# A change to a kernel

A Trainium2 kernel in raw Bass. Each change is traced through the code before it is run; then its result is given, and at the end why.

## The inputs

From the reference program:

~~~python
kernel_name = 'mk_adaln_d2_jaxref_r8_0a9a56'
~~~

The reference program's inputs, by name, type and shape:

~~~text
L0_attn_x: float32 [4, 512, 128]
L0_attn_Wqkv: float32 [384, 128]
L0_attn_Wout: float32 [128, 128]
L0_attn_bout: float32 [128]
L0_ffn_rms_w: float32 [128]
L0_ffn_gate_w: float32 [8, 128]
L0_ffn_W1: float32 [8, 128, 512]
L0_ffn_b1: float32 [8, 512]
L0_ffn_W2: float32 [8, 512, 128]
L0_ffn_b2: float32 [8, 128]
L0_c: float32 [4, 128]
L0_wmod: float32 [128, 768]
L1_attn_past_states: float32 [2, 1, 256, 128]
L1_attn_Wq: float32 [128, 128]
L1_attn_bq: float32 [128]
L1_attn_Wk: float32 [128, 128]
L1_attn_bk: float32 [128]
L1_attn_Wv: float32 [128, 128]
L1_attn_bv: float32 [128]
L1_attn_Wo: float32 [128, 128]
L1_attn_bo: float32 [128]
L1_attn_Wrq: float32 [128, 128]
L1_attn_brq: float32 [128]
L1_attn_Wrk: float32 [128, 128]
L1_attn_brk: float32 [128]
L1_attn_Wrv: float32 [128, 128]
L1_attn_brv: float32 [128]
L1_attn_Wg: float32 [256, 128]
L1_attn_bg: float32 [128]
L1_ffn_Wg: float32 [128, 8]
L1_ffn_W1: float32 [8, 128, 512]
L1_ffn_W3: float32 [8, 128, 512]
L1_ffn_W2: float32 [8, 512, 128]
L1_c: float32 [4, 128]
L1_wmod: float32 [128, 768]
~~~

## The kernel

This version passes the check below. Parts that the changes do not touch are left out, as marked.

~~~python
from contextlib import ExitStack
import concourse.bass as bass
from concourse import mybir
F32 = mybir.dt.float32
F32R = mybir.dt.float32r
BF16 = mybir.dt.bfloat16
I32 = mybir.dt.int32
U32 = mybir.dt.uint32
ALU = mybir.AluOpType
ACT = mybir.ActivationFunctionType
AX = mybir.AxisListType
NB, NT, D, H, DH = 4, 16, 128, 16, 8
F, E = 512, 8
SCALE = DH ** -0.5
HI = -4096
QKW = 1040
BR = {"qkv": (0, 384), "o0": (384, 128), "o1": (512, 128), "rq": (640, 128), "rkv": (768, 256), "g": (1024, 128)}
NBR = 1152
SLOTS = (NT + E - 1, 2 * NT + E - 1)
def call(method, *args, **kw):
    return method, args, kw
class Queues:
    ENGINES = ("pe", "dve", "act", "pool", "sp")
    def __init__(self, nc, ctx):
        self.nc, self.ctx = nc, ctx
        self.items = {e: [] for e in self.ENGINES}
        self.sems = {e: ctx.enter_context(nc.semaphore("s_" + e)) for e in self.ENGINES}
        self.count = {}
    def put(self, eng, fn, *waits, sig=True):
        if sig:
            self.count[eng] = self.count.get(eng, 0) + 1
        self.items[eng].append((flat(waits), fn, eng if sig else None, 1))
        return (eng, self.count.get(eng, 0))
    def dma(self, eng, sem, fn, *waits):
        if sem not in self.sems:
            self.sems[sem] = self.ctx.enter_context(self.nc.semaphore("d_" + sem))
        self.count[sem] = self.count.get(sem, 0) + 16
        self.items[eng].append((flat(waits), fn, sem, 16))
        return (sem, self.count[sem])
    def now(self, *engs):
        return [(e, self.count[e]) for e in engs if self.count.get(e)]
# ... lines 42 to 57 left out
def flat(waits):
    out = []
    for w in waits:
        if isinstance(w, list):
            out += flat(w)
        elif w is not None:
            out.append(w)
    return out
def drive(*gens):
    play({0: list(gens)}, [])
def play(starts, later):
    active, n = [], 0
    while active or later or any(k >= n for k in starts):
        active += starts.get(n, []) + later
        later.clear()
        for g in list(active):
            try:
                next(g)
            except StopIteration:
                active.remove(g)
        n += 1
def slow(g):
    for _ in g:
        yield
        yield
def program(nc, d):
    with ExitStack() as ctx:
        Q = Queues(nc, ctx)
        base = (nc.sbuf_base + 63) // 64 * 64
        top = [base]
        def at(name, shape, dt, off):
            return nc.alloc_sbuf_tensor_at(name, shape, dt, offset=off)
        def sb(name, shape, dt=F32):
            n = 4 if dt != BF16 else 2
            for s in shape[1:]:
                n *= s
            off = top[0]
            top[0] = (off + n + 63) // 64 * 64
            return at(name, shape, dt, off)
        def ps(name, n):
            return ctx.enter_context(nc.psum_tensor(name, [128, n], F32))
# ... lines 99 to 105 left out
        ones2 = sb("ones2", [2, 128], F32R)
# ... lines 107 to 130 left out
        W2 = sb("W2", [128, E, 4, D])
        wmod = [at(f"wmod{l}", [128, 768], F32, fw0 + 3072 * l) for l in range(2)]
        scb = at("scb", [128, 8, 128], F32, fw0 + 6144)
        maskf = at("maskf", [128, 128], F32, fw0 + 10240)
        brf = at("brf", [2, NBR], F32, fw0 + 10752)
        brh = at("brh", [2, NBR], F32, fw0 + 10752 + 4 * NBR)
        zero = at("zero", [128, 128], F32, fw0 + 10752 + 8 * NBR)
        RKbd = at("RKbd", [128, 4, 4, 512], F32R, fw0)
        att0 = top[0]
        QK = [sb(f"QK{i}", [128, 4, QKW]) for i in range(2)]
# ... lines 141 to 147 left out
        M = [sb(f"M{i}", [128, 4, 4, 2]) for i in range(2)]
        R = sb("R", [128, 4, 4])
# ... lines 150 to 156 left out
        RV = sb("RV", [128, 4, H, 32])
# ... lines 158 to 173 left out
        carry = sb("carry", [128, NT + 1, E])
        cmp = sb("cmp", [128, E, NT])
        tiles = sb("tiles", [128, E])
        cum = sb("cum", [128, E])
        basee = sb("basee", [128, E])
        pick = sb("pick", [128, NT, E])
        posf = sb("posf", [128, NT])
        pos = [sb(f"pos{i}", [128, NT], U32) for i in range(2)]
        ecmp = sb("ecmp", [1, SLOTS[1], E])
        eidf = sb("eidf", [1, SLOTS[1]])
        eid = sb("eid", [1, SLOTS[1]], I32)
        W3 = sb("W3", [128, E, F])
        Xs_off = top[0]
        Xs = sb("Xs", [128, SLOTS[1], D])
        XsT = [sb(f"XsT{i}", [128, 4, 128]) for i in range(3)]
        w1d = [sb(f"w1d{i}", [128, F]) for i in range(2)]
        w3d = [sb(f"w3d{i}", [128, F]) for i in range(2)]
        w2d = [sb(f"w2d{i}", [128, 4, D]) for i in range(2)]
        b1d = [sb(f"b1d{i}", [2, F], F32R) for i in range(2)]
        b2d = [sb(f"b2d{i}", [2, D], F32R) for i in range(2)]
        hbuf = [sb(f"hbuf{i}", [128, 4, 128]) for i in range(2)]
        gbuf = [sb(f"gbuf{i}", [128, 512]) for i in range(2)]
        Yt = [sb(f"Yt{i}", [128, D]) for i in range(4)]
        b1r = sb("b1r", [2, E, F], F32R)
        b2r = sb("b2r", [2, E, D], F32R)
        ffn_end = top[0]
        bf = at("bf", [2, E * F], F32, Xs_off)
        Xs2 = at("Xs2", [2, E * F], F32, Xs_off + 16384)
        G = [at(f"G{i}", [128, NT, D], F32, Xs_off + 8192 * i) for i in range(2)]
        assert ffn_end <= att_end
        Xd = [nc.dram_tensor(f"Xd{l}", (SLOTS[l] * 128, D), F32, kind="Internal").ap() for l in range(2)]
        Yd = [nc.dram_tensor(f"Yd{l}", (SLOTS[l] * 128, D), F32, kind="Internal").ap() for l in range(2)]
        ld = {}
        def load(key, out, src, *w):
            ld[key] = Q.dma("sp", "ld_" + key, call(nc.sync.dma_start, out, src), *w)
        load("c", cT[:, :], d["cT"])
        load("wm0", wmod[0][:, :], d["wmod0"])
        for b in range(NB):
            load(f"x{b}", x[:, 4 * b:4 * b + 4, :], d["x"][b].rearrange("(t p) n -> p t n", p=128))
        load("id", ident[:, :], d["ident"])
        load("mask", maskf[:, :], d["mask"])
        load("wqkv0", wqkv[0][:, :], d["wqkv0"])
        load("wo0", wo[0][:, :], d["wo0"])
# ... lines 217 to 225 left out
        load("wg", wg[:, :, :], d["wg"].rearrange("(c p) n -> p c n", p=128))
        t_ones = Q.put("pool", call(nc.gpsimd.memset, ones2[:, :].bitcast(F32), 1.0))
        t_zero = Q.put("pool", call(nc.gpsimd.memset, zero[:, :], 0.0))
        for l in range(2):
            ld["zero", l] = Q.dma("sp", f"zero{l}", call(
                nc.sync.dma_start, Xd[l].rearrange("(s p) n -> p s n", p=128),
                zero[:, :].unsqueeze(1).broadcast_to([128, SLOTS[l], D])), t_zero)
        def two_rows(out, src, tmp, *w):
            h = Q.put("dve", call(nc.vector.tensor_scalar, tmp.bitcast(I32), src.bitcast(I32), HI, None,
                                  ALU.bitwise_and), ld["cols2"], *w)
            lo = Q.put("dve", call(nc.vector.tensor_tensor, src, src, tmp, ALU.subtract), h)
            lo = Q.put("dve", call(nc.vector.tensor_scalar, src, src, cols2[:, 1:2], None, ALU.mult), lo)
            return Q.put("dve", call(nc.vector.scalar_tensor_tensor, out, tmp, cols2[:, 0:1], src, ALU.mult, ALU.add),
                         lo)
        t_brow = two_rows(brow[:, :], brf[:, :], brh[:, :], ld["brow"])
        t_z = {}
        for i in range(2):
# ... lines 243 to 250 left out
        t_onesm = Q.put("pool", call(nc.gpsimd.memset, onesm, 1.0))
        t_idb = Q.put("dve", call(nc.vector.tensor_copy, identb[:, :], ident[:, :]), ld["id"])
        t_mkb = Q.put("dve", call(nc.vector.tensor_copy, maskb[:, :], maskf[:, :]), ld["mask"])
        S = {"misc": [], "pv": [], "mx": [[], []], "st": [[], []], "E": [[] for _ in range(4)],
             "xh": [], "hT": [], "oT": [], "Ksb": [[], []], "Kbd": [[t_z["kbd", i]] for i in range(3)],
             "Qa": [[], []], "Qb": [[], []], "PVs": [[], []], "M": [[], []], "R": [],
             "QK": [[t_z["qk", i]] for i in range(2)], "V": [[t_z["v", i]] for i in range(2)],
             "Ot": [[] for _ in range(4)], "outs": [[], []], "outT": [[], []], "ei": 0, "mi": 0, "si": 0}
        def pe(fn, *w, sig=False):
            return Q.put("pe", fn, *w, sig=sig)
        def dve(fn, *w):
            return Q.put("dve", fn, *w)
        def act(fn, *w):
            return Q.put("act", fn, *w)
        def pool(fn, *w):
            return Q.put("pool", fn, *w)
        def transposes(src, n, *w):
            for t in range(n):
                tok = pe(call(nc.tensor.transpose, misc[:, t * 128:(t + 1) * 128], src(t), ident[:, :]),
                         S["misc"], ld["id"], *w, sig=(t == n - 1))
            return tok
# ... lines 272 to 309 left out
        def ln_stats(waits, eps):
            tok = []
            for t in range(NT):
                tok.append(dve(call(nc.vector.bn_stats, stats[:, t, :], x[:, t, :]), waits(t)))
            for t in range(NT):
                a = dve(call(nc.vector.bn_aggr, mv[:, t, :], stats[:, t, :]), tok[t], S.get("mv"))
            a = dve(call(nc.vector.tensor_scalar, rstd[:, :, :], mv[:, :, 1:2], eps, None, ALU.add), a)
            a = act(call(nc.scalar.activation, rstd[:, :, :], rstd[:, :, :], ACT.Sqrt), a)
            return dve(call(nc.vector.reciprocal, rstd[:, :, :], rstd[:, :, :]), a)
        def split_q(buf, src, n, waits):
            q = QK[buf]
            def v(o):
                return q[:, 0:n, 0:512].rearrange("p t (h r) -> p t h r", r=32)[:, :, :, o:o + 8]
# ... lines 323 to 353 left out
                def qk(o, t=t):
                    return q[:, t, :].rearrange("p (two n) -> p two n", two=2)[:, :, 0:512] \
                        .rearrange("p two (h r) -> p two h r", r=32)[:, :, :, o:o + 8]
# ... lines 357 to 390 left out
        def qprep(u):
            kind, k, b, g = units[u]
            i, q = u % 2, QK[k % 2]
            tok = transposes(lambda t: q[:, t, g * 128:(g + 1) * 128], 4, S["rdy", k])
            S["qa", u] = act(call(nc.scalar.activation, Qa[i][:, :], misc[:, :], ACT.Copy), tok, S["Qa"][i])
            S["misc"] = [S["qa", u]]
            yield
# ... lines 398 to 433 left out
                def col(c, mc=mc, p=p):
                    return mc[:, :, :, 24 + 2 * p + c]
# ... lines 436 to 469 left out
            def finish(p, tok):
                a = act(call(nc.scalar.activation, PVs[p][:, :], pv[:, :], ACT.Copy), tok, S["PVs"][p])
                S["pv"] = [a]
                later.append(finish2(p, a, p == 1 and rec))
# ... lines 474 to 533 left out
        def all_of(k):
            return [S["o", k, g] for g in range(4)]
        def residual(l, b, src, w, which):
            gm = modB[l][b][:, which * 128:(which + 1) * 128].unsqueeze(1).broadcast_to([128, 4, 128])
            tmp = oT[:, :].rearrange("p (t n) -> p t n", t=4)
            a = dve(call(nc.vector.tensor_tensor, tmp, src.rearrange("p (t n) -> p t n", t=4), gm, ALU.mult),
                    w, t_modB[l][b])
            xx = x[:, 4 * b:4 * b + 4, :]
            return a, dve(call(nc.vector.tensor_tensor, xx, xx, tmp, ALU.add), a)
        def project(lhs, wt, bias, waits):
            for t in range(4):
                sl = slice(t * 128, (t + 1) * 128)
                pe(call(nc.tensor.matmul, misc[:, sl], ones2[:, :], brs[bias], start=True, stop=False),
                   S["misc"], t_ones, t_brow)
                for n, (lt, w) in enumerate(zip(lhs, wt)):
                    tok = pe(call(nc.tensor.matmul, misc[:, sl], lt[:, sl], w, start=False,
                                                                        stop=(n == len(lhs) - 1)),
                             waits, sig=(t == 3 and n == len(lhs) - 1))
            return tok
        def epi0(b, k):
            o = Ot[k % 4]
            tok = transposes(lambda t: o[:, t, :], 4, all_of(k))
            S["Ot"][k % 4] = [tok]
            a = act(call(nc.scalar.activation, oT[:, :], misc[:, :], ACT.Copy), tok, S["oT"])
            S["misc"] = [a]
            yield
            tok = project([oT], [wo[0][:, :]], "o0", [a, ld["wo0"]])
            a, z = residual(0, b, misc[:, :], [tok], 0)
            S["misc"] = [a]
            S["oT"] = [z]
            S["x", b] = z
        def epi_self(b, k, k2):
            o, p = Ot[k % 4], b % 2
            tok = transposes(lambda t: o[:, t, :], 4, all_of(k))
            S["Ot"][k % 4] = [tok]
            a = act(call(nc.scalar.activation, oT[:, :], misc[:, :], ACT.Copy), tok, S["oT"])
            S["misc"] = [a]
            yield
            tok = project([oT], [wo[1][:, :]], "o1", [a, ld["wo1"]])
            S["oT"] = [tok]
            a = act(call(nc.scalar.activation, outs[p][:, :], misc[:, :], ACT.Copy), tok, S["outs"][p])
            S["misc"] = [a]
            yield
            tok = transposes(lambda t: outs[p][:, t * 128:(t + 1) * 128], 4, a)
            a2 = act(call(nc.scalar.activation, outT[p][:, :], misc[:, :], ACT.Copy), tok, S["outT"][p])
            S["misc"] = [a2]
            S["out", b] = [a, a2]
            yield
            tok = project([outT[p]], [wrq[:, :]], "rq", [a2, ld["wrq"]])
            a, r = split_q(k2 % 2, misc[:, :], 4, [tok] + S["QK"][k2 % 2])
            S["misc"] = [a]
            S["QK"][k2 % 2] = list(r)
            S["rdy", k2] = r
        def epi_rec(b, k):
            o, p = Ot[k % 4], b % 2
            tok = transposes(lambda t: o[:, t, :], 4, all_of(k))
            a = act(call(nc.scalar.activation, oT[:, :], misc[:, :], ACT.Copy, scale=0.5), tok, S["oT"])
            S["misc"] = [a]
            yield
            tok = project([outT[p], oT], [wg[:, 0, :], wg[:, 1, :]], "g", [a, S["out", b], ld["wg"]])
            S["outT"][p] = [tok]
            a = act(call(nc.scalar.activation, oT[:, :], misc[:, :], ACT.Tanh, scale=0.5), tok)
            S["misc"] = [a]
            yield
            a = dve(call(nc.vector.tensor_scalar, oT[:, :], oT[:, :], 0.5, 0.5, ALU.mult, ALU.add), a)
            of = o[:, :, :].rearrange("p t n -> p (t n)")
            m = dve(call(nc.vector.scalar_tensor_tensor, of, of, 0.5, outs[p][:, :], ALU.mult, ALU.subtract),
                    all_of(k), S["out", b], tok)
            a = pool(call(nc.gpsimd.tensor_tensor, oT[:, :], oT[:, :], of, ALU.mult), a, m)
            S["Ot"][k % 4] = [a]
            a = pool(call(nc.gpsimd.tensor_tensor, oT[:, :], oT[:, :], outs[p][:, :], ALU.add), a)
            S["outs"][p] = [a]
            yield
# ... lines 607 to 610 left out
        def pipeline(prep):
            starts = {}
            for u in range(len(units)):
                for step, g in ((16 * u + 2, kprep(u)), (16 * u + 6, qprep(u)), (16 * u + 10, front(u)),
                                (16 * u + 32, back(u))):
                    starts.setdefault(step, []).append(g)
            for step, g in prep:
                starts.setdefault(step, []).append(slow(g))
            play(starts, later)
        lnt = ln_stats(lambda t: ld[f"x{t // 4}"], 1e-5)
        units[:] = [("L0", b, b, g) for b in range(NB) for g in range(4)]
        drive(prep_qkv(0, 0, 0, lnt))
        pipeline([(64 * b - 24, prep_qkv(0, b, b, lnt)) for b in range(1, NB)]
                 + [(64 * b + 106, epi0(b, b)) for b in range(NB)])
        def ffn(l):
            every = Q.now("pe", "dve", "act", "pool", "sp")
            ns = SLOTS[l]
            xw = [S["x", b] for b in range(NB)]
            if l == 0:
                t1 = Q.dma("sp", "bf", call(nc.sync.dma_start, bf[:, :], d["b1"]), every)
                t1 = two_rows(b1r[:, :, :].rearrange("p e f -> p (e f)"), bf[:, :], Xs2[:, :], t1)
                t2 = Q.dma("sp", "bf", call(nc.sync.dma_start, bf[:, 0:E * D], d["b2"]), t1)
                t_b = two_rows(b2r[:, :, :].rearrange("p e f -> p (e f)"), bf[:, 0:E * D], Xs2[:, 0:E * D], t2)
                wld = [ld["w1"], ld["w2"], t_b]
            else:
                wld = []
                for key, out, src in (("l1w1", W1[:, :, :], d["L1W1"].rearrange("e p f -> p e f")),
                                      ("l1w3", W3[:, :, :], d["L1W3"].rearrange("e p f -> p e f")),
                                      ("l1w2", W2[:, :, :, :].rearrange("p e c n -> p (e c) n"),
                                       d["L1W2"].rearrange("e (c p) n -> p (e c) n", p=128))):
                    wld.append(Q.dma("sp", "ld_" + key, call(nc.sync.dma_start, out, src), every))
            lnt = ln_stats(lambda t: xw, 1e-5)
            for n in range(NT):
                a = dve(call(nc.vector.tensor_scalar, fh[:, n, :], x[:, n, :], mv[:, n, 0:1], rstd[:, n, :],
                             ALU.subtract, ALU.mult), lnt, every)
            S["mv"] = [a]
            for b in range(NB):
                f4 = fh[:, 4 * b:4 * b + 4, :]
                cb = modB[l][b][:, 384:512].unsqueeze(1).broadcast_to([128, 4, 128])
                sbm = modB[l][b][:, 256:384].unsqueeze(1).broadcast_to([128, 4, 128])
                m = dve(call(nc.vector.tensor_tensor, f4, f4, cb, ALU.mult), a, t_modB[l][b])
                m = dve(call(nc.vector.tensor_tensor, f4, f4, sbm, ALU.add), m)
            a = m
            if l == 0:
                f = None
                for n in range(NT):
                    f = act(call(nc.scalar.activation, fsq[:, :], fh[:, n, :], ACT.Square, accum_out=ms[:, n:n + 1]),
                            a, every, f)
                f = dve(call(nc.vector.tensor_scalar, ms[:, :], ms[:, :], 1.0 / D, 1e-6, ALU.mult, ALU.add), f)
                f = act(call(nc.scalar.activation, ms[:, :], ms[:, :], ACT.Sqrt), f)
                f = dve(call(nc.vector.reciprocal, ms[:, :], ms[:, :]), f)
                for n in range(NT):
                    a = dve(call(nc.vector.tensor_scalar, fh[:, n, :], fh[:, n, :], ms[:, n:n + 1], None, ALU.mult), f)
            for b in range(NB):
                tok = transposes(lambda t, b=b: fh[:, 4 * b + t, :], 4, a)
                dst = xnT[:, b * 512:(b + 1) * 512]
                if l == 0:
                    z = dve(call(nc.vector.tensor_scalar, dst, misc[:, :], rmsw[:, 0:1], None, ALU.mult), tok,
                            ld["rms"])
                else:
                    z = act(call(nc.scalar.activation, dst, misc[:, :], ACT.Copy), tok, every)
                S["misc"] = [z]
            for n in range(NT):
                tok = pe(call(nc.tensor.matmul, misc[:, n * 8:n * 8 + 8], xnT[:, n * 128:(n + 1) * 128],
                              gate_w[l][:, :], start=True, stop=True), z, S["misc"], ld[f"gw{l}"], sig=(n == NT - 1))
            a = dve(call(nc.vector.tensor_copy, lg[:, :, :], misc[:, 0:128].rearrange("p (n e) -> p n e", e=8)), tok)
            S["misc"] = [a]
# ... lines 678 to 683 left out
            def col(t, i):
                return t[:, :, i:i + 1].broadcast_to([128, NT, E])
            top_k = l + 1
            for i in range(top_k):
                c = dve(call(nc.vector.tensor_tensor, hot[i][:, :, :], io, col(ixf, i), ALU.is_equal), g, ld["iotas"])
            if l == 0:
                members = hot[0]
            else:
                members = both
                c = dve(call(nc.vector.tensor_tensor, both[:, :, :], hot[0][:, :, :], hot[1][:, :, :], ALU.add), c)
            flat2 = members[:, :, :].rearrange("p n e -> p (n e)")
            pe(call(nc.tensor.matmul, misc[:, 0:128], tri[:, :], flat2, start=True, stop=True), c, S["misc"], ld["tri"])
            tok = pe(call(nc.tensor.matmul, misc[:, 128:256], onesm, flat2, start=True, stop=True), t_onesm, sig=True)
            a = dve(call(nc.vector.tensor_copy, rank[:, :, :], misc[:, 0:128].rearrange("p (n e) -> p n e", e=E)), tok)
            a = dve(call(nc.vector.tensor_copy, tot[:, :, :], misc[:, 128:256].rearrange("p (n e) -> p n e", e=E)), tok)
            S["misc"] = [a]
            z = dve(call(nc.vector.memset, carry[:, 0, :], 0.0))
            for n in range(NT):
                z = dve(call(nc.vector.tensor_tensor, carry[:, n + 1, :], carry[:, n, :], tot[:, n, :], ALU.add), z, a)
            cnt = carry[:, NT, :].unsqueeze(2).broadcast_to([128, E, NT])
            steps = iotas[:, 8:8 + NT].unsqueeze(1).broadcast_to([128, E, NT])
            z = dve(call(nc.vector.tensor_tensor, cmp[:, :, :], cnt, steps, ALU.is_gt), z)
            z = dve(call(nc.vector.tensor_reduce, tiles[:, :], cmp[:, :, :], AX.X, ALU.add), z)
            z = dve(call(nc.vector.tensor_copy, cum[:, 0:1], tiles[:, 0:1]), z)
            for i in range(1, E):
                z = dve(call(nc.vector.tensor_tensor, cum[:, i:i + 1], cum[:, i - 1:i], tiles[:, i:i + 1], ALU.add), z)
            ecum = z
            z = dve(call(nc.vector.tensor_tensor, basee[:, :], cum[:, :], tiles[:, :], ALU.subtract), z)
            z = dve(call(nc.vector.tensor_scalar, basee[:, :], basee[:, :], 128.0, None, ALU.mult), z)
            z = dve(call(nc.vector.tensor_tensor, rank[:, :, :], rank[:, :, :], carry[:, 0:NT, :], ALU.add), z)
            z = dve(call(nc.vector.tensor_tensor, rank[:, :, :], rank[:, :, :],
                         basee[:, :].unsqueeze(1).broadcast_to([128, NT, E]), ALU.add), z)
            t_pos = []
            for i in range(top_k):
                z = dve(call(nc.vector.tensor_tensor, pick[:, :, :], rank[:, :, :], hot[i][:, :, :], ALU.mult), z)
                z = dve(call(nc.vector.tensor_reduce, posf[:, :], pick[:, :, :], AX.X, ALU.add), z)
                z = dve(call(nc.vector.tensor_copy, pos[i][:, :], posf[:, :]), z)
                t_pos.append(z)
            scat = []
            for n in range(NT):
                for i in range(top_k):
                    scat.append(Q.dma("pool", f"scat{l}", call(
                        nc.gpsimd.indirect_dma_start, Xd[l], bass.IndirectOffsetOnAxis(pos[i][:, n:n + 1], 0),
                        fh[:, n, :], None), t_pos[i], ld["zero", l]))
            xl = []
            half = (ns + 1) // 2
            for h0, h1 in ((0, half), (half, ns)):
                xl.append(Q.dma("sp", f"xs{l}{h0}", call(
                    nc.sync.dma_start, Xs[:, h0:h1, :],
                    Xd[l].rearrange("(s p) n -> p s n", p=128)[:, h0:h1, :]), scat[-1], wld[-1] if l == 0 else None,
                    every))
            ej = iotas[0:1, 24:24 + ns].unsqueeze(2).broadcast_to([1, ns, E])
            cu = cum[0:1, :].unsqueeze(1).broadcast_to([1, ns, E])
            z = dve(call(nc.vector.tensor_tensor, ecmp[:, 0:ns, :], ej, cu, ALU.is_ge), ecum)
            z = dve(call(nc.vector.tensor_reduce, eidf[:, 0:ns], ecmp[:, 0:ns, :], AX.X, ALU.add), z)
            z = dve(call(nc.vector.tensor_scalar, eidf[:, 0:ns], eidf[:, 0:ns], float(E - 1), None, ALU.min), z)
            t_eid = dve(call(nc.vector.tensor_copy, eid[:, 0:ns], eidf[:, 0:ns]), z)
            if l == 0:
                h = dve(call(nc.vector.tensor_tensor, ex[:, :, :], lg[:, :, :], col(mx8, 0), ALU.subtract))
                h = act(call(nc.scalar.activation, ex[:, :, :], ex[:, :, :], ACT.Exp), h)
                h = dve(call(nc.vector.tensor_reduce, wts[0][:, :], ex[:, :, :], AX.X, ALU.add), h)
                t_w = dve(call(nc.vector.reciprocal, wts[0][:, :], wts[0][:, :]), h)
            else:
                h = dve(call(nc.vector.tensor_tensor, wts[1][:, :], mx8[:, :, 1], mx8[:, :, 0], ALU.subtract))
                h = act(call(nc.scalar.activation, wts[1][:, :], wts[1][:, :], ACT.Exp), h)
                h = dve(call(nc.vector.tensor_scalar, wts[0][:, :], wts[1][:, :], 1.0, None, ALU.add), h)
                h = dve(call(nc.vector.reciprocal, wts[0][:, :], wts[0][:, :]), h)
                t_w = dve(call(nc.vector.tensor_tensor, wts[1][:, :], wts[1][:, :], wts[0][:, :], ALU.mult), h)
            def expert_copies(j):
                i = j % 2
                v = nc.vector.value_load(eid[0:1, j:j + 1], min_val=0, max_val=E - 1)
                e1 = bass.ds(v, 1)
                nc.vector.tensor_copy(w1d[i][:, :], W1[:, e1, :].rearrange("p o f -> p (o f)"))
                if l == 0:
                    nc.vector.tensor_copy(b1d[i][:, :], b1r[:, e1, :].rearrange("p o f -> p (o f)"))
                    nc.vector.tensor_copy(b2d[i][:, :], b2r[:, e1, :].rearrange("p o f -> p (o f)"))
                else:
                    nc.vector.tensor_copy(w3d[i][:, :], W3[:, e1, :].rearrange("p o f -> p (o f)"))
                return nc.vector.tensor_copy(w2d[i][:, :, :].rearrange("p c n -> p (c n)"),
                                             W2[:, e1, :, :].rearrange("p o c n -> p (o c n)"))
            hb = [st[0][:, 0:512], st[0][:, 512:1024], st[1][:, 0:512], st[1][:, 512:1024]]
            hfree = [S["st"][0], S["st"][0], S["st"][1], S["st"][1]]
            yfree = [S["mx"][0], S["mx"][1]]
            wfree, xfree = [[], []], [[], [], []]
            hbfree, gfree, ytfree = [[], []], [[], []], [[] for _ in range(4)]
            t_wd, t_x, t_h, ydma = {}, {}, {}, []
            def get_weights(j):
                t_wd[j] = dve(call(expert_copies, j), t_eid, wld, wfree[j % 2], every)
            def get_x(q):
                m = min(4, ns - 4 * q)
                tok = transposes(lambda t: Xs[:, 4 * q + t, :], m, xl)
                dst = XsT[q % 3][:, 0:m, :].rearrange("p s n -> p (s n)")
                if l == 0:
                    a = dve(call(nc.vector.tensor_scalar, dst, misc[:, 0:128 * m], rmsw[:, 0:1], None, ALU.mult),
                            tok, xfree[q % 3], every)
                else:
                    a = dve(call(nc.vector.tensor_copy, dst, misc[:, 0:128 * m]), tok, xfree[q % 3], every)
                S["misc"] = [a]
                t_x[q] = a
            def hidden(j):
                i = j % 2
                xt = XsT[(j // 4) % 3][:, j % 4, :]
                bk = (2 * i, 2 * i + 1) if l else (j % 4,)
                ws = [t_wd[j], t_x[j // 4]]
                for s_, w in zip(bk, (w1d[i], w3d[i])):
                    for f in range(4):
                        fs = slice(f * 128, (f + 1) * 128)
                        if l == 0:
                            pe(call(nc.tensor.matmul, hb[s_][:, fs], b1d[i][:, fs], ones2[:, :], start=True,
                                    stop=False), ws, hfree[s_], t_ones)
                        tok = pe(call(nc.tensor.matmul, hb[s_][:, fs], w[:, fs], xt, start=(l == 1), stop=True),
                                 ws, hfree[s_], sig=(f == 3))
                ho = hbuf[i][:, :, :].rearrange("p f n -> p (f n)")
                if l == 0:
                    a = act(call(nc.scalar.activation, ho, hb[bk[0]], ACT.Silu), tok, hbfree[i], every)
                    hfree[bk[0]] = [a]
                else:
                    a = act(call(nc.scalar.activation, gbuf[i][:, :], hb[bk[0]], ACT.Silu), tok, gfree[i], every)
                    hfree[bk[0]] = [a]
                    a = dve(call(nc.vector.tensor_tensor, ho, hb[bk[1]], gbuf[i][:, :], ALU.mult), a, hbfree[i])
                    hfree[bk[1]] = [a]
                    gfree[i] = [a]
                t_h[j] = a
                if j % 4 == 3:
                    xfree[(j // 4) % 3] = [tok]
            def output(j):
                i = j % 2
                y = mx[i][:, 0:128]
                if l == 0:
                    pe(call(nc.tensor.matmul, y, ones2[:, :], b2d[i][:, :], start=True, stop=False), t_wd[j], yfree[i])
                for f in range(4):
                    tok = pe(call(nc.tensor.matmul, y, hbuf[i][:, f, :], w2d[i][:, f, :], start=(l == 1 and f == 0),
                                  stop=(f == 3)), t_h[j], yfree[i], sig=(f == 3))
                hbfree[i] = [tok]
                wfree[i] = [tok]
                a = act(call(nc.scalar.activation, Yt[j % 4][:, :], y, ACT.Copy), tok, ytfree[j % 4], every)
                yfree[i] = [a]
                t = Q.dma("sp", f"y{l}{j % 4}", call(nc.sync.dma_start, Yd[l][j * 128:(j + 1) * 128, :],
                                                     Yt[j % 4][:, :]), a)
                ytfree[j % 4] = [t]
                ydma.append(t)
            get_weights(0)
            get_x(0)
            get_weights(1)
            get_x(1)
            for j in range(ns):
                hidden(j)
                if j:
                    output(j - 1)
                    if j + 1 < ns:
                        get_weights(j + 1)
                if j % 4 == 2 and 4 * (j // 4 + 2) < ns:
                    get_x(j // 4 + 2)
            output(ns - 1)
            S["st"] = [hfree[0] + hfree[1], hfree[2] + hfree[3]]
            S["mx"] = yfree
            for b in range(NB):
                gt = []
                for n in range(4 * b, 4 * b + 4):
                    for i in range(top_k):
                        gt.append(Q.dma("pool", f"gath{l}{b}", call(
                            nc.gpsimd.indirect_dma_start, G[i][:, n, :], None, Yd[l],
                            bass.IndirectOffsetOnAxis(pos[i][:, n:n + 1], 0)), ydma[-4:], t_x[(ns - 1) // 4]))
                gs = [G[i][:, 4 * b:4 * b + 4, :] for i in range(top_k)]
                for i in range(top_k):
                    wb = wts[i][:, 4 * b:4 * b + 4].unsqueeze(2).broadcast_to([128, 4, D])
                    a = dve(call(nc.vector.tensor_tensor, gs[i], gs[i], wb, ALU.mult), gt[-1], t_w)
                if top_k == 2:
                    a = dve(call(nc.vector.tensor_tensor, gs[0], gs[0], gs[1], ALU.add), a)
                gm = modB[l][b][:, 128:256].unsqueeze(1).broadcast_to([128, 4, 128])
                xx = x[:, 4 * b:4 * b + 4, :]
                a = dve(call(nc.vector.tensor_tensor, gs[0], gs[0], gm, ALU.mult), a)
                S["x", b] = dve(call(nc.vector.tensor_tensor, xx, xx, gs[0], ALU.add), a)
        ffn(0)
        every = Q.now("pe", "dve", "act", "pool", "sp")
        for i in range(2):
            a = pool(call(nc.gpsimd.memset, QK[i][:, :, :], 0.0), every)
            S["QK"][i] = [pool(call(nc.gpsimd.memset,
                QK[i][:, :, 512:1024].rearrange("p t (h r) -> p t h r", r=32)[:, :, :, 24:26], -1.0), a)]
            a = pool(call(nc.gpsimd.memset, Va[i][:, :, :, :], 0.0), every)
            S["V"][i] = [pool(call(nc.gpsimd.memset, Va[i][:, :, :, 8:9], 1.0), a)]
        for i in range(3):
            S["Kbd"][i] = [pool(call(nc.gpsimd.memset, Kbd[i][:, :, :].bitcast(F32), 0.0), every)]
        a = pool(call(nc.gpsimd.memset, RV[:, :, :, :], 0.0), every)
        t_rv = pool(call(nc.gpsimd.memset, RV[:, :, :, 8:9], 1.0), a)
        t_rk0 = pool(call(nc.gpsimd.memset, RKbd[:, :, :, :].bitcast(F32), 0.0), every)
        for key in ("xh", "hT", "oT", "R"):
            S[key] = list(every)
        for key in ("Ksb", "Qa", "Qb", "PVs", "M", "outs", "outT"):
            S[key] = [list(every), list(every)]
        S["E"] = [list(every) for _ in range(4)]
        S["Ot"] = [list(every) for _ in range(4)]
        for k in [k for k in S if isinstance(k, tuple) and k[0] in ("rdy", "kbd", "qb", "o")]:
            del S[k]
        tp = Q.dma("sp", "past", call(nc.sync.dma_start,
            xh[:, :].rearrange("p (s n) -> p s n", s=4),
            d["past"].rearrange("q o (c p) n -> p (q o c) n", p=128)), every)
        tok = transposes(lambda t: xh[:, t * 128:(t + 1) * 128], 4, tp)
        S["xh"] = [tok]
        a = act(call(nc.scalar.activation, hT[:, :], misc[:, :], ACT.Copy), tok, S["hT"])
        S["misc"] = [a]
        kq = QK[1]
        k4 = kq[:, :, 512:1024].rearrange("p t (h r) -> p t h r", r=32)
        for t in range(4):
            pe(call(nc.tensor.matmul, misc[:, 0:256], ones2[:, :], brs["rkv"], start=True, stop=False),
               S["misc"], t_ones, t_brow)
            tok = pe(call(nc.tensor.matmul, misc[:, 0:256], hT[:, t * 128:(t + 1) * 128], wrkv[:, :], start=False,
                                             stop=True), a, ld["wrkv"], sig=True)
            s = misc[:, 0:128].rearrange("p (h r) -> p h r", r=8)
            h = dve(call(nc.vector.tensor_scalar, k4[:, t, :, 8:16].bitcast(I32), s.bitcast(I32), HI, None,
# ... lines 894 to 903 left out
        for g in range(4):
# ... lines 905 to 908 left out
            for j in range(4):
                r = slice(32 * j, 32 * j + 32)
                t = Q.dma("sp", f"rkbd{i}", call(nc.sync.dma_start,
                    RKbd[r, g, j, :].bitcast(F32), Ksb[i][r, :].bitcast(F32)),
                          a, t_rk0)
# ... lines 914 to 924 left out
        for k, (kind, b) in enumerate(seq):
            if k:
                prep.append((64 * k - 20, epi_self(b, where["self", b], k)) if kind == "rec" else
                            (64 * k - 24, prep_qkv(1, b, k, lnt)))
            if kind == "rec":
# ... lines 930 to 932 left out
        tok = None
        for b in range(NB):
            tok = Q.dma("sp", "out", call(nc.sync.dma_start,
                d["out"][b].rearrange("(t p) n -> p t n", p=128), x[:, 4 * b:4 * b + 4, :]), S["x", b])
        Q.items["sp"].append(([tok], None, None, 0))
        block = ctx.enter_context(nc.Block())
        @block.sync
        def _(e):
            Q.emit("sp", e)
        @block.gpsimd
        def _(e):
            Q.emit("pool", e)
        @block.scalar
        def _(e):
            Q.emit("act", e)
        @block.tensor
        def _(e):
            Q.emit("pe", e)
        @block.vector
        def _(e):
            Q.emit("dve", e)
def kernel(**inputs):
    import numpy as np
    import concourse.bacc as bacc
    from concourse.bass_utils import run_bass_kernel_spmd as run
    a = {k: np.ascontiguousarray(v) for k, v in inputs.items()}
    def order(w):
        return np.ascontiguousarray(np.concatenate([w[:, 128 * i:128 * i + 128] for i in (0, 1, 2, 5, 3, 4)], axis=1))
    q = np.arange(128)
    arrays = {
        "x": a["L0_attn_x"],
        "cT": np.concatenate([a["L0_c"].T, a["L1_c"].T], axis=1),
        "wmod0": order(a["L0_wmod"]),
        "wmod1": order(a["L1_wmod"]),
        "ident": np.eye(128, dtype=np.float32),
        "mask": np.where(q[None, :] > q[:, None], -1e30, 0.0).astype(np.float32),
        "tri": np.triu(np.ones((128, 128), np.float32), 1),
        "iotas": np.tile(np.concatenate([np.arange(8), 128 * np.arange(16), np.arange(40)]).astype(np.float32), (128, 1)),
        "cols2": np.eye(2, dtype=np.float32),
        "brow": np.tile(np.concatenate([a["L1_attn_bq"], a["L1_attn_bk"], a["L1_attn_bv"], a["L0_attn_bout"],
                                        a["L1_attn_bo"], a["L1_attn_brq"], a["L1_attn_brk"], a["L1_attn_brv"],
                                        a["L1_attn_bg"]]), (2, 1)),
        "b1": np.tile(a["L0_ffn_b1"].reshape(1, -1), (2, 1)),
        "b2": np.tile(a["L0_ffn_b2"].reshape(1, -1), (2, 1)),
        "wqkv0": a["L0_attn_Wqkv"].T,
        "wo0": a["L0_attn_Wout"].T,
        "gatew0": a["L0_ffn_gate_w"].T,
        "rmsw": a["L0_ffn_rms_w"][:, None],
        "L0W1": a["L0_ffn_W1"],
        "L0W2": a["L0_ffn_W2"],
        "past": a["L1_attn_past_states"],
        "wqkv1": np.concatenate([a["L1_attn_Wq"], a["L1_attn_Wk"], a["L1_attn_Wv"]], axis=1),
        "wo1": a["L1_attn_Wo"],
        "wrq": a["L1_attn_Wrq"],
        "wrkv": np.concatenate([a["L1_attn_Wrk"], a["L1_attn_Wrv"]], axis=1),
        "wg": a["L1_attn_Wg"],
        "gatew1": a["L1_ffn_Wg"],
        "L1W1": a["L1_ffn_W1"],
        "L1W3": a["L1_ffn_W3"],
        "L1W2": a["L1_ffn_W2"],
    }
    nc = bacc.Bacc("TRN2", target_bir_lowering=False, num_devices=1)
    host, aps = {}, {}
    for name, v in arrays.items():
        host["in_" + name] = np.ascontiguousarray(v)
        aps[name] = nc.dram_tensor("in_" + name, v.shape, mybir.dt.from_np(v.dtype), kind="ExternalInput").ap()
    aps["out"] = nc.dram_tensor("out_0", (4, 512, 128), mybir.dt.float32, kind="ExternalOutput").ap()
# ... lines 1000 to 1003 left out
~~~

## The check

Each version is built for the chip and then run in the instruction-level simulator with its race detector on. The run must end, and the outputs must be finite and agree with the reference within bounds. A version can fail by a data race, a semaphore race, a deadlock, NaN or inf, wrong values, a read of memory that it has not written, or a refusal by the build. The simulator fills memory that was never written with NaN and refuses most reads of bytes that still belong to an earlier tile.

## Change 1, to the kernel above

~~~diff
--- before.py
+++ after.py
@@ -16,6 +16,7 @@
 QKW = 1040
 BR = {"qkv": (0, 384), "o0": (384, 128), "o1": (512, 128), "rq": (640, 128), "rkv": (768, 256), "g": (1024, 128)}
 NBR = 1152
+NW = 4
 SLOTS = (NT + E - 1, 2 * NT + E - 1)
 def call(method, *args, **kw):
     return method, args, kw
@@ -186,19 +187,17 @@
         Xs_off = top[0]
         Xs = sb("Xs", [128, SLOTS[1], D])
         XsT = [sb(f"XsT{i}", [128, 4, 128]) for i in range(3)]
-        w1d = [sb(f"w1d{i}", [128, F]) for i in range(2)]
-        w3d = [sb(f"w3d{i}", [128, F]) for i in range(2)]
-        w2d = [sb(f"w2d{i}", [128, 4, D]) for i in range(2)]
-        b1d = [sb(f"b1d{i}", [2, F], F32R) for i in range(2)]
-        b2d = [sb(f"b2d{i}", [2, D], F32R) for i in range(2)]
-        hbuf = [sb(f"hbuf{i}", [128, 4, 128]) for i in range(2)]
+        w1d = [sb(f"w1d{i}", [128, F]) for i in range(NW)]
+        w3d = [sb(f"w3d{i}", [128, F]) for i in range(NW)]
+        w2d = [sb(f"w2d{i}", [128, 4, D]) for i in range(NW)]
+        b1d = [sb(f"b1d{i}", [128, 4]) for i in range(NW)]
+        b2d = [sb(f"b2d{i}", [128, D]) for i in range(NW)]
+        hbuf = [sb(f"hbuf{i}", [128, 4, 128]) for i in range(3)]
         gbuf = [sb(f"gbuf{i}", [128, 512]) for i in range(2)]
         Yt = [sb(f"Yt{i}", [128, D]) for i in range(4)]
-        b1r = sb("b1r", [2, E, F], F32R)
-        b2r = sb("b2r", [2, E, D], F32R)
+        b1s = sb("b1s", [128, E, 4])
+        b2s = sb("b2s", [128, E, D])
         ffn_end = top[0]
-        bf = at("bf", [2, E * F], F32, Xs_off)
-        Xs2 = at("Xs2", [2, E * F], F32, Xs_off + 16384)
         G = [at(f"G{i}", [128, NT, D], F32, Xs_off + 8192 * i) for i in range(2)]
         assert ffn_end <= att_end
         Xd = [nc.dram_tensor(f"Xd{l}", (SLOTS[l] * 128, D), F32, kind="Internal").ap() for l in range(2)]
@@ -627,11 +626,11 @@
             ns = SLOTS[l]
             xw = [S["x", b] for b in range(NB)]
             if l == 0:
-                t1 = Q.dma("sp", "bf", call(nc.sync.dma_start, bf[:, :], d["b1"]), every)
-                t1 = two_rows(b1r[:, :, :].rearrange("p e f -> p (e f)"), bf[:, :], Xs2[:, :], t1)
-                t2 = Q.dma("sp", "bf", call(nc.sync.dma_start, bf[:, 0:E * D], d["b2"]), t1)
-                t_b = two_rows(b2r[:, :, :].rearrange("p e f -> p (e f)"), bf[:, 0:E * D], Xs2[:, 0:E * D], t2)
-                wld = [ld["w1"], ld["w2"], t_b]
+                wld = [ld["w1"], ld["w2"],
+                       Q.dma("sp", "b1", call(nc.sync.dma_start, b1s[:, :, :].rearrange("p e c -> p (e c)"), d["b1"]),
+                             every),
+                       Q.dma("sp", "b2", call(nc.sync.dma_start, b2s[:, :, :].rearrange("p e n -> p (e n)"), d["b2"]),
+                             every)]
             else:
                 wld = []
                 for key, out, src in (("l1w1", W1[:, :, :], d["L1W1"].rearrange("e p f -> p e f")),
@@ -730,7 +729,7 @@
             for h0, h1 in ((0, half), (half, ns)):
                 xl.append(Q.dma("sp", f"xs{l}{h0}", call(
                     nc.sync.dma_start, Xs[:, h0:h1, :],
-                    Xd[l].rearrange("(s p) n -> p s n", p=128)[:, h0:h1, :]), scat[-1], wld[-1] if l == 0 else None,
+                    Xd[l].rearrange("(s p) n -> p s n", p=128)[:, h0:h1, :]), scat[-1],
                     every))
             ej = iotas[0:1, 24:24 + ns].unsqueeze(2).broadcast_to([1, ns, E])
             cu = cum[0:1, :].unsqueeze(1).broadcast_to([1, ns, E])
@@ -750,13 +749,13 @@
                 h = dve(call(nc.vector.reciprocal, wts[0][:, :], wts[0][:, :]), h)
                 t_w = dve(call(nc.vector.tensor_tensor, wts[1][:, :], wts[1][:, :], wts[0][:, :], ALU.mult), h)
             def expert_copies(j):
-                i = j % 2
+                i = j % NW
                 v = nc.vector.value_load(eid[0:1, j:j + 1], min_val=0, max_val=E - 1)
                 e1 = bass.ds(v, 1)
                 nc.vector.tensor_copy(w1d[i][:, :], W1[:, e1, :].rearrange("p o f -> p (o f)"))
                 if l == 0:
-                    nc.vector.tensor_copy(b1d[i][:, :], b1r[:, e1, :].rearrange("p o f -> p (o f)"))
-                    nc.vector.tensor_copy(b2d[i][:, :], b2r[:, e1, :].rearrange("p o f -> p (o f)"))
+                    nc.vector.tensor_copy(b1d[i][:, :], b1s[:, e1, :].rearrange("p o f -> p (o f)"))
+                    nc.vector.tensor_copy(b2d[i][:, :], b2s[:, e1, :].rearrange("p o f -> p (o f)"))
                 else:
                     nc.vector.tensor_copy(w3d[i][:, :], W3[:, e1, :].rearrange("p o f -> p (o f)"))
                 return nc.vector.tensor_copy(w2d[i][:, :, :].rearrange("p c n -> p (c n)"),
@@ -764,11 +763,11 @@
             hb = [st[0][:, 0:512], st[0][:, 512:1024], st[1][:, 0:512], st[1][:, 512:1024]]
             hfree = [S["st"][0], S["st"][0], S["st"][1], S["st"][1]]
             yfree = [S["mx"][0], S["mx"][1]]
-            wfree, xfree = [[], []], [[], [], []]
-            hbfree, gfree, ytfree = [[], []], [[], []], [[] for _ in range(4)]
+            wfree, xfree = [[] for _ in range(NW)], [[], [], []]
+            hbfree, gfree, ytfree = [[], [], []], [[], []], [[] for _ in range(4)]
             t_wd, t_x, t_h, ydma = {}, {}, {}, []
             def get_weights(j):
-                t_wd[j] = dve(call(expert_copies, j), t_eid, wld, wfree[j % 2], every)
+                t_wd[j] = dve(call(expert_copies, j), t_eid, wld, wfree[j % NW], every)
             def get_x(q):
                 m = min(4, ns - 4 * q)
                 tok = transposes(lambda t: Xs[:, 4 * q + t, :], m, xl)
@@ -785,22 +784,22 @@
                 xt = XsT[(j // 4) % 3][:, j % 4, :]
                 bk = (2 * i, 2 * i + 1) if l else (j % 4,)
                 ws = [t_wd[j], t_x[j // 4]]
-                for s_, w in zip(bk, (w1d[i], w3d[i])):
+                for s_, w in zip(bk, (w1d[j % NW], w3d[j % NW])):
                     for f in range(4):
                         fs = slice(f * 128, (f + 1) * 128)
-                        if l == 0:
-                            pe(call(nc.tensor.matmul, hb[s_][:, fs], b1d[i][:, fs], ones2[:, :], start=True,
-                                    stop=False), ws, hfree[s_], t_ones)
-                        tok = pe(call(nc.tensor.matmul, hb[s_][:, fs], w[:, fs], xt, start=(l == 1), stop=True),
+                        tok = pe(call(nc.tensor.matmul, hb[s_][:, fs], w[:, fs], xt, start=True, stop=True),
                                  ws, hfree[s_], sig=(f == 3))
-                ho = hbuf[i][:, :, :].rearrange("p f n -> p (f n)")
+                ho = hbuf[j % 3]
                 if l == 0:
-                    a = act(call(nc.scalar.activation, ho, hb[bk[0]], ACT.Silu), tok, hbfree[i], every)
+                    for f in range(4):
+                        a = act(call(nc.scalar.activation, ho[:, f, :], hb[bk[0]][:, f * 128:(f + 1) * 128], ACT.Silu,
+                                     bias=b1d[j % NW][:, f:f + 1]), tok, hbfree[j % 3], every)
                     hfree[bk[0]] = [a]
                 else:
                     a = act(call(nc.scalar.activation, gbuf[i][:, :], hb[bk[0]], ACT.Silu), tok, gfree[i], every)
                     hfree[bk[0]] = [a]
-                    a = dve(call(nc.vector.tensor_tensor, ho, hb[bk[1]], gbuf[i][:, :], ALU.mult), a, hbfree[i])
+                    a = dve(call(nc.vector.tensor_tensor, ho[:, :, :].rearrange("p f n -> p (f n)"), hb[bk[1]],
+                                 gbuf[i][:, :], ALU.mult), a, hbfree[j % 3])
                     hfree[bk[1]] = [a]
                     gfree[i] = [a]
                 t_h[j] = a
@@ -809,32 +808,36 @@
             def output(j):
                 i = j % 2
                 y = mx[i][:, 0:128]
+                for f in range(4):
+                    tok = pe(call(nc.tensor.matmul, y, hbuf[j % 3][:, f, :], w2d[j % NW][:, f, :], start=(f == 0),
+                                  stop=(f == 3)), t_h[j], yfree[i], sig=(f == 3))
+                hbfree[j % 3] = [tok]
                 if l == 0:
-                    pe(call(nc.tensor.matmul, y, ones2[:, :], b2d[i][:, :], start=True, stop=False), t_wd[j], yfree[i])
-                for f in range(4):
-                    tok = pe(call(nc.tensor.matmul, y, hbuf[i][:, f, :], w2d[i][:, f, :], start=(l == 1 and f == 0),
-                                  stop=(f == 3)), t_h[j], yfree[i], sig=(f == 3))
-                hbfree[i] = [tok]
-                wfree[i] = [tok]
-                a = act(call(nc.scalar.activation, Yt[j % 4][:, :], y, ACT.Copy), tok, ytfree[j % 4], every)
+                    a = dve(call(nc.vector.tensor_tensor, Yt[j % 4][:, :], y, b2d[j % NW][:, :], ALU.add), tok,
+                            ytfree[j % 4], every)
+                    wfree[j % NW] = [a]
+                else:
+                    a = act(call(nc.scalar.activation, Yt[j % 4][:, :], y, ACT.Copy), tok, ytfree[j % 4], every)
+                    wfree[j % NW] = [tok]
                 yfree[i] = [a]
                 t = Q.dma("sp", f"y{l}{j % 4}", call(nc.sync.dma_start, Yd[l][j * 128:(j + 1) * 128, :],
                                                      Yt[j % 4][:, :]), a)
                 ytfree[j % 4] = [t]
                 ydma.append(t)
-            get_weights(0)
-            get_x(0)
-            get_weights(1)
-            get_x(1)
-            for j in range(ns):
-                hidden(j)
-                if j:
-                    output(j - 1)
-                    if j + 1 < ns:
-                        get_weights(j + 1)
+            for q in range(2):
+                get_x(q)
+            for j in range(2):
+                get_weights(j)
+            lag = 2
+            for j in range(ns + lag):
+                if j + 2 < ns:
+                    get_weights(j + 2)
+                if j < ns:
+                    hidden(j)
                 if j % 4 == 2 and 4 * (j // 4 + 2) < ns:
                     get_x(j // 4 + 2)
-            output(ns - 1)
+                if j >= lag:
+                    output(j - lag)
             S["st"] = [hfree[0] + hfree[1], hfree[2] + hfree[3]]
             S["mx"] = yfree
             for b in range(NB):
@@ -972,8 +975,8 @@
         "brow": np.tile(np.concatenate([a["L1_attn_bq"], a["L1_attn_bk"], a["L1_attn_bv"], a["L0_attn_bout"],
                                         a["L1_attn_bo"], a["L1_attn_brq"], a["L1_attn_brk"], a["L1_attn_brv"],
                                         a["L1_attn_bg"]]), (2, 1)),
-        "b1": np.tile(a["L0_ffn_b1"].reshape(1, -1), (2, 1)),
-        "b2": np.tile(a["L0_ffn_b2"].reshape(1, -1), (2, 1)),
+        "b1": a["L0_ffn_b1"].reshape(8, 4, 128).transpose(2, 0, 1).reshape(128, 32),
+        "b2": np.tile(a["L0_ffn_b2"].reshape(1, -1), (128, 1)),
         "wqkv0": a["L0_attn_Wqkv"].T,
         "wo0": a["L0_attn_Wout"].T,
         "gatew0": a["L0_ffn_gate_w"].T,
~~~

### Trace

1. The hunks, in order.
 - `NW = 4` is added.
 - w1d, w3d, w2d go from 2 to 4 slots. b1d becomes four [128,4] F32, b2d four [128,D] F32, and hbuf three. b1r/b2r become b1s [128,E,4] and b2s [128,E,D]. bf and Xs2 (aliases of Xs) go.
 - ffn(0): the two_rows chain is replaced by two DMAs, on semaphores "b1" and "b2".
 - The Xs loads lose the wait on `wld[-1]`.
 - expert_copies: slot `j % NW`, with biases from b1s/b2s.
 - wfree has NW lists, hbfree three; get_weights waits on `wfree[j % NW]`.
 - hidden: bias matmuls go, start=True, hbuf[j % 3], four Silu calls with a bias in layer 0.
 - output: bias matmul goes; in layer 0 a DVE add of b2d evacuates y; wfree is set per branch.
 - The driving loop: prefetch of j + 2 first, then hidden(j), get_x, output(j - 2).
 - Host arrays b1 and b2 get new layouts.

2. Space. Per-partition growth: w1d, w3d and w2d add 4096 bytes each (12288); hbuf adds 2048; b2d goes from 1024 to 2048 (+1024). b1d goes from 4096 to 4 × 64 = 256 (-3840). b1r to b1s is 16384 to 128 (-16256). b2r to b2s is 4096 to 4096. The net is -4736, so `assert ffn_end <= att_end` is easier to meet than before. G ends at Xs_off + 16384, inside the 39 × 512 = 19968 bytes of Xs.

3. Are the bias bytes right? Host b1 is `reshape(8, 4, 128).transpose(2, 0, 1)`, so element [p, 4e + c] is b1[e, 128c + p]. hidden leaves feature 128f + p on partition p in columns f*128 onward, and `bias=b1d[j % NW][:, f:f + 1]` is a [128,1] operand. The Trainium skill says an ACTIVATE computes func(scale * in + bias) and takes such a pointer operand. b2 is tiled over 128 partitions, and y has tokens on partitions, so the DVE add takes one PSUM and one SBUF input of shape [128,128]. Legal and of the right layout.

4. Are b1s and b2s written before the copies? Both DMAs wait on `every`, and get_weights waits on `wld`, which holds both tokens. Each semaphore carries one DMA of 16. Closed for the first read.

5. Does the Xs load miss something with `wld[-1]` gone? That wait guarded bf and Xs2, which lay on Xs. Both are gone, and the load still waits on `scat[-1]` and `every`. Closed by the removal of the aliases.

6. Do the matmul start flags still hold? In layer 0, each 128-column part of hb gets a single matmul with start=True and stop=True, so nothing accumulates across parts; in output the four matmuls into y start at f == 0. The bank is private to that j until the evacuation: `hfree[bk[0]] = [a]` holds the last of the four Silu calls, in order on ACT. Closed.

7. hbuf, three slots with lag 2. hidden(3) uses slot 0 and waits on hbfree[0]. output(0) is emitted at trip j = 2, before hidden(3) at trip 3, so the token is there: `hbfree[j % 3] = [tok]`. At a middle trip, hidden(10) uses slot 1, last read by output(7) at trip 9. Closed.

8. Weight slots, four of them, with the prefetch at the head of the trip. Is the reader of a slot already recorded when the slot is overwritten? The first trips by hand:
 - Before the loop: get_weights(0) slot 0, get_weights(1) slot 1, all wfree lists empty.
 - j = 0: get_weights(2) slot 2, hidden(0). No output.
 - j = 1: get_weights(3) slot 3, hidden(1). No output.
 - j = 2: get_weights(4) slot 4 % 4 = 0, with `wfree[j % NW]` still `[]`; then hidden(2), get_x(2), and only then `output(j - lag)`, which is output(0).

 So output(0) reads `w2d[j % NW]` = w2d[0], yet the copy for j = 4 into w2d[0] was queued before it and received no token from it. `wfree[j % NW] = [a]` for slot 0 is first set at the end of trip 2.

9. Does some other wait order them? get_weights(4) waits on t_eid, wld, an empty list and `every`. All of these come before the slot loop. On the DVE queue in layer 0 the entries between include get_x(0), get_x(1) and get_weights 0 to 3; none waits on a hidden matmul or on a Silu. In the other direction, output(0) waits on `t_h[j]` (ACT for j = 0) and yfree[0]. On PE before it stand hidden(2), which waits on t_wd[2], t_x[0] and hfree, and get_x(2), which waits on S["misc"] from get_x(1) and on xl. None is as late as t_wd[4]. So the DVE write of w2d[0] and the PE read of w2d[0] have no order.

10. The same copy also overwrites w1d[0] and b1d[0]. Those are read by hidden(0) on PE and by its Silu calls on ACT. The DVE copy for j = 4 waits for neither, so these pairs are unordered as well on that side. Engines are independent processors that meet only through semaphores, as the Trainium skill's architecture overview states, so queue positions on different engines give no order here.

11. A middle trip, j = 10: get_weights(12) takes slot 0, whose current owner is 8. output(8) is emitted at the end of trip 10. wfree[0] then holds output(4)'s token, one round stale. The fault repeats through the last prefetch, j = ns - 3 = 20 in layer 0: get_weights(22) takes slot 2, owned by 18, whose output comes later in that trip. Layer 1 behaves alike with w3d in place of the biases.

12. Values too: in layer 0 the add of `b2d[j % NW][:, :]` for j = 0 sits on the DVE queue after the copies for j = 4, so it reads the bias of slot 4's expert. Whenever the experts of slots 0 and 4 differ, the result is wrong. That is a consequence seen at the comparison, after the run.

13. Remaining places. Yt in layer 0 is written by DVE after `ytfree[j % 4]`, and its store waits on that token. XsT: get_x(2) at trip 2 takes slot 2, unused; get_x(3) at trip 6 takes slot 0, released by hidden(3). The gathers wait on `ydma[-4:]`, the last four stores on four separate semaphores. No wait forms a cycle, since every token is made earlier in the program.

14. Weighing. The lag of 2 and a prefetch distance of 2 put the overwrite of a slot ahead of its reader's release in the same trip. The unordered accesses to w1d, b1d and w2d exist on every schedule from get_weights(4) in layer 0; wrong values would follow only at the end. The forecast is a data race, reported first on the four-slot weight buffers.

Verdict before the run: it fails with a data race (chance of passing: 3 in 100).

### Result

The version failed with a data race.

~~~text
RaceCondition: Single-core race (core 0)
WRITE(w1d0_163) without proper synchronization with prior op READ(w1d0_163) which is PE instruction #1679, but this WRITE is only synchronized with PE instructions through #1678.
Prior Instruction I-4847 :  PE Matmult wait:S[s_dve]>=667 out=[dt.float32@st0_set:[[1024, 128], [1, 128]]] in=[dt.float32@XsT0_160_set:[[512, 128], [1, 128]], dt.float32@w1d0_163_set:[[512, 128], [1, 128]]] start_tensor_calc=True stop_tensor_calc=True tile_size=(128, 128) tile_position=(0, 0) 
Current Instruction I-10367 : DVE TensorCopy out=[dt.float32@w1d0_163_set:[[512, 128], [1, 512]]] in=[dt.float32@W1_85_set:R[DVE_tmp_10372][[4096, 128], [1, 512]]] 
~~~

## Trying a fix

Steps 8 and 10 found it. DVE I-10367 is the copy of `get_weights(4)` into w1d0; PE #1679, I-4847, is the first matmul of `hidden(0)`. DVE is synchronized only through PE #1678, because `wfree[0]` is still empty at the copy.

~~~diff
--- before.py
+++ after.py
@@ -831,6 +831,4 @@
             lag = 2
             for j in range(ns + lag):
-                if j + 2 < ns:
-                    get_weights(j + 2)
                 if j < ns:
                     hidden(j)
@@ -839,4 +837,6 @@
                 if j >= lag:
                     output(j - lag)
+                if j + 2 < ns:
+                    get_weights(j + 2)
             S["st"] = [hfree[0] + hfree[1], hfree[2] + hfree[3]]
             S["mx"] = yfree
~~~

At trip j, output(j - 2) now records its token before get_weights(j + 2) takes the same slot. That token follows the hidden matmuls, the Silu calls, the output matmuls and, in layer 0, the b2d add. Weights for j + 2 still precede hidden(j + 2), and every wait names an earlier token, so no cycle appears. Space and counts are unchanged. What remains is a second fault that the race hid, such as wrong bias values; that seems unlikely. Chance of passing: 93 in 100.

The patched version passed the check.

The run confirms the order of the patched loop in the simulator; the patched version was not run on a chip. The patch cures the fault: each refill now reads the release that `output(j - lag)` has just recorded. It gives up the place of the prefetch at the head of the trip, so on DVE the copies stand behind that trip's evacuations. The prefetch distance of two, the four slots and the lag remain.

## Why change 1 failed

A refill may wait only on a release that the program has already recorded. Before the change this held: `get_weights(j + 1)` came after `output(j - 1)`, the previous owner of its slot. On a chip the fault is real too: the Trainium skill's architecture overview says that engines synchronize only through semaphores, and the add for j = 0 would read b2d[0] after its overwrite (not run).

The trace in hindsight. The forecast was right. Steps 8 and 10 decided it.

Step 11 is false in "Layer 1 behaves alike with w3d in place of the biases": in layer 1 the DVE multiply of hidden(0) waits for ACT, which waited for the last w3 matmul, and that multiply precedes get_weights(4) on DVE. The w1d and w3d reads are ordered there; w2d stays exposed. Steps 11 and 14 are also too wide for w1d in layer 0: from get_weights(5) on, DVE has already waited for the output of an earlier trip, which stands on PE behind the hidden matmuls that read that slot. Only get_weights(4) leaves w1d unordered, while b1d and w2d stay exposed in the later trips.

Steps 1 and 5 are loose on Xs2: it began 16384 bytes into Xs and ran 12800 bytes past its end, over XsT, w1d and part of w3d; its removal closes that too. The result confirms step 10 for w1d; it does not name the w2d pair of step 9. The wrong bias of step 12 was not reached in the failing run; the patched version does not have it, since get_weights(4) follows output(0).

To carry over. When the place of a prefetch, its lag or the number of slots changes in a loop over reused slots, check, at the first reuse and at a later one, that the previous owner's release is in the wait list before the refill reads that list in program order, or that another wait orders the refill after every read of the slot. Here prefetch distance 2 plus lag 2 equals the four slots, so the refill must follow output in the same trip.
